# A change to a kernel

A Trainium2 kernel in raw Bass. Each change is traced through the code before it is run; then its result is given, and at the end why.

## The inputs

From the reference program:

~~~python
kernel_name = 'mk_xattn_ffn_d1_seqx_r8_fc46c3'
~~~

The reference program's inputs, by name, type and shape:

~~~text
x: float32 [32, 56, 512]
ctx_4096: float32 [32, 1500, 512]
L0_xattn_Wq: float32 [1536, 512]
L0_xattn_Wk: float32 [384, 512]
L0_xattn_Wv: float32 [384, 512]
L0_xattn_Wo: float32 [512, 1536]
L0_ffn_W_gate: float32 [512, 8]
L0_ffn_b_gate: float32 [8]
L0_ffn_W_e: float32 [8, 512, 512]
L0_ffn_b_e: float32 [8, 512]
~~~

## The kernel

This version passes the check below. Parts that the changes do not touch are left out, as marked.

~~~python
from contextlib import ExitStack
import concourse.bass as bass
from concourse import mybir
F32 = mybir.dt.float32
F32R = mybir.dt.float32r
U32 = mybir.dt.uint32
ALU = mybir.AluOpType
ACT = mybir.ActivationFunctionType
AX = mybir.AxisListType
P = 128
B, Q, D = 32, 56, 512
S = 1500
H, KV, HD = 16, 4, 96
G = H // KV
E = 8
EPS = 1e-5
SCALE = float(HD) ** -0.5
KT = D // P
ROWS = B * Q
SL = S + Q
GQ = G * Q
KD = KV * HD
HH = H * HD
PIECE = P - HD
KTILES = KD // P
CHUNKS = 3
CS = S // CHUNKS
HALVES_C = 2
KH = KT // HALVES_C
LOADS = CHUNKS * HALVES_C
RAW = 3
VT = 125
VTC = CS // VT
NVT = S // VT
GROUPS = 4
GR = ROWS // GROUPS
RT = 112
GT = GR // RT
MQ = HH // P
MK = MQ + KTILES
NOUT = MK + GT
WQP = HH // KD
# ... lines 43 to 50 stand in the diff
AHEAD = 3
PRING = 4
NPROJ = CHUNKS * KTILES + NVT
NHI = 2 * CHUNKS * KTILES + NVT
OT = ROWS // P
HT = HH // P
WOT = HT // LOADS
EARLY = 1
LATE = E - EARLY
SPLIT_TILES = (OT - 6, OT - 5)
RAW_E = 3
HEAD_PIECES = [(0, 0, 96, 0), (0, 96, 32, 1), (1, 0, 64, 1), (1, 64, 64, 2), (2, 0, 32, 2), (2, 32, 96, 3)]
ROW_LOADS = 16 * (1 + len(HEAD_PIECES))
START = 1
TERMS = ((0, 0), (0, 1), (1, 0))
def wait_apart(eng, sem, value, waited):
    eng.wait_ge(sem, value)
    eng.sem_inc(waited, 1)
def f(ap):
    return ap.bitcast(F32)
def load_ctx(sp, stream, io, b, n, first=False):
    if not (first and n < RAW):
        sp.wait_ge(stream["lo"], b * LOADS + n - RAW + 1)
    k = n % HALVES_C * KH
    sp.dma_start(stream["raw"][:, n % RAW], io["ctx"][b, n // HALVES_C, :, k:k + KH, :]).then_inc(stream["loaded"][n % RAW], 16)
def split(pool, stream, b, n, raw, parts):
    wait_apart(pool, stream["loaded"][n % RAW], b * 32 + n // RAW * 16 + 16, stream["waited"])
    hi, lo = parts
    pool.tensor_scalar(hi, raw, 1.0, 0.0, ALU.mult, ALU.add).then_inc(stream["hi"], 1)
    pool.wait_ge(stream["hi"], b * LOADS + n + 1)
    pool.tensor_tensor(lo, raw, f(hi), ALU.subtract).then_inc(stream["lo"], 1)
# ... lines 82 to 84 left out
def load_wo(sp, stream, io, n):
    sp.wait_ge(stream["lo"], B * LOADS + n - RAW + 1)
# ... lines 87 to 91 left out
def load_rows(sp, scratch, t, att, rz, loaded):
    cols = bass.ds(t * P, P)
    sp.dma_start(att, scratch["att"].rearrange("(k p) r -> p k r", p=P)[:, :, cols]).then_inc(loaded, 16)
    for k, p0, n, h in HEAD_PIECES:
        src = scratch["rz"][:, cols].rearrange("(a h) r -> h a r", h=4)[h:h + 1]
        sp.dma_start(rz[p0:p0 + n].rearrange("p (a k) r -> p a k r", k=3)[:, :, k, :],
                     src.broadcast_to([n, HT // 3, P])).then_inc(loaded, 16)
def load_normed(sp, scratch, early, t, s):
    sp.dma_start(early["xt"][:, s], scratch["xt"][t]).then_inc(early["tile_loaded"][s], 16)
    sp.dma_start(early["x1"][:, s], scratch["x1"][t]).then_inc(early["tile_loaded"][s], 16)
def project(nc, w, stream, io, scratch):
    with ExitStack() as ctx:
        sb = lambda name, shape, dt=F32: ctx.enter_context(nc.sbuf_tensor(name, shape, dt))
        sem = lambda name: ctx.enter_context(nc.semaphore(name))
        w_raw = sb("w_raw", [P, 2, KT, KD])
        wq = [sb(f"wq_{n}", [P, KT, HH], F32R) for n in ("hi", "lo")]
# ... lines 108 to 115 left out
        xt = [sb(f"xt_{n}", [P, KT, GR], F32R) for n in ("hi", "lo")]
        out = [sb(f"proj_out_{n}", [P, OSLOTS, GR], F32R) for n in ("hi", "lo")]
        pt = [ctx.enter_context(nc.psum_tensor(f"ps_xt{i}", [P, GR], F32)) for i in range(KT)]
        po = [ctx.enter_context(nc.psum_tensor(f"ps_out{i}", [P, GR], F32)) for i in range(OBANKS)]
# ... lines 120 to 123 left out
        consts = sem("consts_ready")
# ... lines 125 to 133 left out
        qk_d = [s.rearrange("m (g c) -> g m c", c=GR) for s in scratch["qk"]]
        v_d = [s.rearrange("(g t r) n -> g t r n", t=GT, r=RT) for s in scratch["v"]]
        cols = lambda i: slice(i * KD, (i + 1) * KD)
# ... lines 137 to 140 left out
        with nc.Block() as block:
# ... lines 142 to 176 left out
            def _(pool):
                pool.memset(eps[:], EPS).then_inc(consts, 1)
                pool.memset(ident[:], 0.0).then_inc(consts, 1)
                pool.wait_ge(consts, 2)
                pool.affine_select(out=ident[:], in_=ident[:], compare_op=ALU.not_equal, fill=1.0, base=0,
                                   pattern=[[-1, P]], channel_multiplier=1).then_inc(consts, 1)
# ... lines 183 to 185 left out
            def _(act):
# ... lines 187 to 189 left out
                def split_out(g, n):
                    act.wait_ge(out_done, START + g * NOUT + n + 1)
                    act.wait_ge(stored[n % OSLOTS], START + g * (32 * uses(n % OSLOTS)) + 32 * (n // OSLOTS))
                    R, N = (P, GR) if n < MK else (RT, KD)
                    act.copy(out[0][0:R, n % OSLOTS, 0:N], po[n % OBANKS][0:R, 0:N]).then_inc(out_hi, 1)
                def turn(g):
                    for k in range(KT):
# ... lines 197 to 199 left out
                        act.copy(xt[0][:, k, :], pt[k][:]).then_inc(xt_hi, 1)
                def split_w(i):
                    act.wait_ge(w_loaded[i % 2], 16 * (i // 2) + 16)
                    act.copy(w_to[i][0], w_raw[:, i % 2]).then_inc(w_hi, 1)
                act.wait_ge(consts, 3)
# ... lines 205 to 208 left out
                def group(g, more, first=False):
                    for n in range(NOUT):
                        split_out(g, n)
                        if first and n % KTILES == 1 and n // KTILES + 2 < len(w_to):
                            split_w(n // KTILES + 2)
# ... lines 214 to 222 left out
            def _(dve):
# ... lines 224 to 235 left out
                def norm(g):
# ... lines 237 to 240 left out
                    for t in range(GT):
                        dve.tensor_scalar(xn[:, t, :], x[:, t, :], mv[:, t, 0:1], rstd[:, t:t + 1],
                                          ALU.subtract, ALU.mult).then_inc(normed, 1)
                def split_out(g, n):
                    dve.wait_ge(out_hi, g * NOUT + n + 1)
                    R, N = (P, GR) if n < MK else (RT, KD)
                    dve.tensor_tensor(out[1][0:R, n % OSLOTS, 0:N], po[n % OBANKS][0:R, 0:N],
                                      f(out[0][0:R, n % OSLOTS, 0:N]), ALU.subtract).then_inc(out_lo, 1)
# ... lines 249 to 260 left out
                def group(g, more, first=False):
                    for n in range(NOUT):
                        split_out(g, n)
                        if first and n % KTILES == 1 and n // KTILES + 2 < len(w_to):
                            split_w(n // KTILES + 2)
# ... lines 266 to 276 left out
            def _(pe):
                for s in (turned, out_done):
                    pe.sem_inc(s, START)
                pe.wait_ge(consts, 3)
                def turn(g):
                    pe.wait_ge(normed, g * GT + GT)
                    pe.wait_ge(xt_lo, START + g * KT)
                    for k in range(KT):
                        for t in range(GT):
                            mm = pe.transpose(pt[k][:, t * RT:(t + 1) * RT], xn[:, t, k * P:(k + 1) * P], ident[0:RT, 0:RT])
                        mm.then_inc(turned, 1)
                def product(g, n):
                    pe.wait_ge(out_lo, START + g * NOUT + max(n - OBANKS + 1, 0))
                    last = 3 * KT - 1
                    for j in range(3 * KT):
# ... lines 292 to 294 left out
                        if n < MK:
                            stat = wq[a][:, k, n * P:(n + 1) * P] if n < MQ else w["wk"][a][:, k, (n - MQ) * P:(n - MQ + 1) * P]
                            mm = pe.matmul(po[n % OBANKS][:, :], stat, xt[b][:, k, :], start=(j == 0), stop=(j == last))
                        else:
                            t = n - MK
                            mm = pe.matmul(po[n % OBANKS][0:RT, 0:KD], xt[a][:, k, t * RT:(t + 1) * RT], w["wv"][b][:, k, :],
                                           start=(j == 0), stop=(j == last))
                    mm.then_inc(out_done, 1)
                def group(g, more):
                    for n in range(NOUT):
                        if n % KTILES == 0 and n <= MK:
                            pe.wait_ge(w_lo, n // KTILES + 1)
                        product(g, n)
                        if n == NOUT - 4 and more:
                            turn(g + 1)
                turn(0)
# ... lines 311 to 316 stand in the diff
        sem = lambda name: ctx.enter_context(nc.semaphore(name))
        ct = stream["parts"]
        kt = [sb("keys_hi", [HD, KV, SL], F32R), sb("keys_lo", [HD + 1, KV, SL], F32R)]
        vt_hi = sb("values_hi", [VT, NVT + 1, KV, HD + 1], F32R)
        vt_lo = sb("values_lo", [VT, NVT + 1, KV, HD], F32R)
# ... lines 322 to 332 stand in the diff
        pav = ctx.enter_context(nc.psum_tensor("ps_attended", [P, 2, 512], F32))
        ctx_lo = stream["lo"]
        qk_loaded, v_loaded = sem("qk_loaded"), sem("v_loaded")
        cleared = sem("ident_cleared")
        consts = sem("consts_ready_a")
# ... lines 338 to 344 stand in the diff
        o_copied, z_inverted = sem("o_copied"), sem("sums_inverted")
        stored = [sem(f"att_stored{i}") for i in range(2)]
        q_d = [s[0:HH].rearrange("(h d) (b q) -> b d h q", d=HD, q=Q) for s in scratch["qk"]]
        k_d = [s[HH:HH + KD].rearrange("(i r) (b q) -> b i r q", r=P, q=Q) for s in scratch["qk"]]
        att_d = scratch["att"].rearrange("(h d) (b q) -> b d h q", d=HD, q=Q)
        rz_d = scratch["rz"].rearrange("h (b q) -> b h q", q=Q)
        with nc.Block() as block:
            @block.sync
            def _(sp):
                for s in stored:
                    sp.sem_inc(s, START)
                def load_qk(b):
                    for i in range(2):
                        sp.dma_start(f(q[i][0:HD, :]).rearrange("d (h q) -> d h q", q=Q), q_d[i][b]).then_inc(qk_loaded, 16)
                        rows = k_d[i][b]
                        sp.dma_start(f(kt[i][0:HD, 0:KTILES, S:SL]),
                                     rows[:, 0:HD].rearrange("i r q -> r i q")).then_inc(qk_loaded, 16)
                        for j in range(KTILES):
                            sp.dma_start(f(kt[i][j * PIECE:(j + 1) * PIECE, KTILES, S:SL]),
                                         rows[j, HD:P]).then_inc(qk_loaded, 16)
                def load_v(b):
                    for i, dst in enumerate((vt_hi[0:Q, NVT, :, 0:HD], vt_lo[0:Q, NVT])):
                        sp.dma_start(f(dst), scratch["v"][i].rearrange("(b q) (h d) -> b q h d", q=Q, d=HD)[b]).then_inc(v_loaded, 16)
                def store_sums(b, h):
                    sp.wait_ge(z_inverted, START + b * H + (h + 1) * G)
                    sp.dma_start(rz_d[bass.ds(b, 1), h * G:(h + 1) * G, :],
                                 osb[HD:HD + 1, h % 2, :].rearrange("d (h q) -> d h q", q=Q)).then_inc(stored[h % 2], 16)
                def store(b, h):
                    sp.wait_ge(o_copied, START + b * KV + h + 1)
                    sp.dma_start(att_d[b, :, h * G:(h + 1) * G, :],
                                 osb[0:HD, h % 2, :].rearrange("d (h q) -> d h q", q=Q)).then_inc(stored[h % 2], 16)
# ... lines 376 to 389 stand in the diff
                for n in range(LOADS):
                    load_wo(sp, stream, io, n)
                for h in range(2):
                    store(B - 1, h)
                for i in range(2):
                    sp.wait_ge(stored[i], START + (B - 1) * 64 + 32)
                sp.wait_ge(stream["lo"], (B + 1) * LOADS)
                load_rows(sp, scratch, 0, *stream["first"], first_loaded)
                for h in range(2, KV):
                    store(B - 1, h)
                store_sums(B - 1, KV - 1)
                for i in range(2):
# ... lines 402 to 414 stand in the diff
                            pool.wait_ge(proj_done, (b - 1) * NPROJ + CHUNKS * KTILES + (n // HALVES_C + 1) * VTC)
                        split_ctx(pool, stream, b, n)
                pool.wait_ge(proj_done, B * NPROJ)
                for n in range(LOADS):
                    split_wo(pool, stream, n)
                pool.wait_ge(first_loaded, ROW_LOADS)
                pool.tensor_tensor(stream["first"][0], stream["first"][0], stream["first"][1], ALU.mult).then_inc(first_scaled, 1)
            @block.scalar
            def _(act):
                for s in (exp_done, o_copied):
                    act.sem_inc(s, START)
                def keys(b, c, i):
                    s = slice(c * CS, (c + 1) * CS)
                    n = c * KTILES + i
                    act.wait_ge(proj_done, b * NPROJ + n + 1)
                    act.copy(kt[0][0:HD, i, s], pproj[n % 2][0:HD, 0:CS]).then_inc(proj_hi, 1)
                    act.copy(kt[0][i * PIECE:(i + 1) * PIECE, KTILES, s], pproj[n % 2][HD:P, 0:CS]).then_inc(proj_hi, 1)
                def values(b, t):
                    n = CHUNKS * KTILES + t
                    act.wait_ge(proj_done, b * NPROJ + n + 1)
                    act.copy(vt_hi[:, t, :, 0:HD], pproj[n % 2][0:VT, 0:KD].rearrange("p (h d) -> p h d", d=HD)).then_inc(proj_hi, 1)
                def exp(b, u):
                    j = u % UNITS
                    R, N = (VT, 2 * GQ) if j < UNITS - 1 else (Q, GQ)
                    act.wait_ge(scores_done, b * NU + u + 1)
                    act.wait_ge(p_lo, START + b * NU + max(u - PRING + 1, 0))
                    act.activation(pr[0:R, u % PRING, 0:N], psc[0:R, u % SBANKS, 0:N], ACT.Exp, scale=SCALE).then_inc(exp_done, 1)
                def probs_hi(b, u):
                    j = u % UNITS
                    R, N = (VT, 2 * GQ) if j < UNITS - 1 else (Q, GQ)
                    act.wait_ge(exp_done, START + b * NU + u + 1)
                    act.wait_ge(pv_done, START + b * NU + max(u - PRING + 1, 0))
                    act.copy(prs[0][0:R, u % PRING, 0:N], pr[0:R, u % PRING, 0:N]).then_inc(p_hi, 1)
                def take_out(b, h):
                    act.wait_ge(pv_done, START + b * NU + (h + 1) * UNITS)
                    act.wait_ge(stored[h % 2], START + b * 64 + 32 * (h // 2))
                    act.copy(osb[0:HD, h % 2, :], pav[0:HD, h % 2, 0:GQ]).then_inc(o_copied, 1)
                with act.Fori(0, B) as b:
                    for c in range(CHUNKS):
                        for i in range(KTILES):
# ... lines 455 to 469 stand in the diff
                            take_out(b, u // UNITS - 1)
                    take_out(b, KV - 1)
            @block.vector
            def _(dve):
                for s in (p_lo, proj_lo, max_done, z_inverted):
                    dve.sem_inc(s, START)
                def keys(b, c, i):
                    s = slice(c * CS, (c + 1) * CS)
                    n = c * KTILES + i
                    dve.wait_ge(proj_hi, b * NHI + 2 * n + 1)
                    dve.tensor_tensor(kt[1][0:HD, i, s], pproj[n % 2][0:HD, 0:CS], f(kt[0][0:HD, i, s]), ALU.subtract)
                    piece = slice(i * PIECE, (i + 1) * PIECE)
                    dve.wait_ge(proj_hi, b * NHI + 2 * n + 2)
                    dve.tensor_tensor(kt[1][piece, KTILES, s], pproj[n % 2][HD:P, 0:CS], f(kt[0][piece, KTILES, s]),
                                      ALU.subtract).then_inc(proj_lo, 1)
                def values(b, t):
                    n = CHUNKS * KTILES + t
                    dve.wait_ge(proj_hi, b * NHI + NHI - NVT + t + 1)
                    dve.tensor_tensor(vt_lo[:, t], pproj[n % 2][0:VT, 0:KD].rearrange("p (h d) -> p h d", d=HD),
# ... lines 489 to 508 stand in the diff
                    dve.wait_ge(p_hi, b * NU + u + 1)
                    dve.tensor_tensor(prs[1][0:R, u % PRING, 0:N], pr[0:R, u % PRING, 0:N], f(prs[0][0:R, u % PRING, 0:N]),
                                      ALU.subtract).then_inc(p_lo, 1)
                def invert_sums(b, h, g):
                    dve.wait_ge(pv_done, START + b * NU + (h + 1) * UNITS)
                    dve.wait_ge(stored[h % 2], START + b * 64 + 32 * (h // 2))
                    s = slice(g * Q, (g + 1) * Q)
                    dve.reciprocal(osb[HD:HD + 1, h % 2, s], pav[HD:HD + 1, h % 2, s]).then_inc(z_inverted, 1)
                def batch(b, first=False):
                    for c in range(CHUNKS):
# ... lines 519 to 537 stand in the diff
                batch(0, first=True)
                with dve.Fori(1, B) as b:
                    batch(b)
                for g in range(G):
                    invert_sums(B - 1, KV - 1, g)
            @block.tensor
            def _(pe):
                pe.sem_inc(pv_done, START)
                def project_keys(b, c, i):
                    n = c * KTILES + i
                    if i == 0:
                        pe.wait_ge(ctx_lo, b * LOADS + (c + 1) * HALVES_C)
                    pe.wait_ge(proj_lo, START + b * NPROJ + max(n - 1, 0))
                    for j in range(3 * KT):
                        a, v = TERMS[j % 3]
                        mm = pe.matmul(pproj[n % 2][:, 0:CS], w["wk"][a][:, j // 3, i * P:(i + 1) * P], ct[v][:, c, j // 3, :],
                                       start=(j == 0), stop=(j == 3 * KT - 1))
                    mm.then_inc(proj_done, 1)
                def project_values(b, t, part):
                    n = CHUNKS * KTILES + t
                    if part == 0:
                        pe.wait_ge(proj_lo, START + b * NPROJ + n - 1)
                    s = slice(t % VTC * VT, (t % VTC + 1) * VT)
                    half = 3 * KT // 2
                    for j in range(part * half, part * half + half):
                        a, v = TERMS[j % 3]
                        mm = pe.matmul(pproj[n % 2][0:VT, 0:KD], ct[a][:, t // VTC, j // 3, s], w["wv"][v][:, j // 3, :],
                                       start=(j == 0), stop=(j == 3 * KT - 1))
                    if part == 1:
                        mm.then_inc(proj_done, 1)
                def max_scores(b, p):
# ... lines 569 to 588 stand in the diff
                        pe.wait_ge(max_done, START + b * PARTS + PARTS)
                    else:
                        pe.wait_ge(exp_done, START + b * NU + u - SBANKS + 1)
                    tiles = (2 * j, 2 * j + 1) if j < UNITS - 1 else (NVT,)
                    for n, t in enumerate(tiles):
                        s = slice(t * VT, min((t + 1) * VT, SL))
                        R = s.stop - s.start
                        o = psc[0:R, u % SBANKS, n * GQ:(n + 1) * GQ]
                        c = slice(h * GQ, (h + 1) * GQ)
# ... lines 598 to 604 stand in the diff
                    h, j = u // UNITS, u % UNITS
                    pe.wait_ge(p_lo, START + b * NU + u + 1)
                    if u == 0:
# ... lines 608 to 643 stand in the diff
def combine(nc, stream, early, io, scratch):
    with ExitStack() as ctx:
        sb = lambda name, shape, dt=F32: ctx.enter_context(nc.sbuf_tensor(name, shape, dt))
        sem = lambda name: ctx.enter_context(nc.semaphore(name))
        wg = sb("w_gate", [P, KT, E])
        bg = sb("b_gate", [1, E])
        ones = sb("ones_g", [1, P])
        ident = sb("ident_g", [P, P])
        iota_u = sb("iota_u", [P, E], mybir.dt.int32)
        iota = sb("iota_f", [P, E])
        eps = sb("eps_g", [P, 1])
        wo = stream["wo"]
        att, rz = ([first, sb(name, [P, HT, P])[:]] for first, name in zip(stream["first"], ("att", "inv_sums")))
        an = sb("att_scaled", [P, HT, P])
        ats = [sb(f"att_{n}", [P, 2, HT, P], F32R) for n in ("hi", "lo")]
# ... lines 659 to 667 left out
        po = [ctx.enter_context(nc.psum_tensor(f"ps_o{i}", [P, D], F32)) for i in range(2)]
        pt = ctx.enter_context(nc.psum_tensor("ps_t", [P, KT, P], F32))
# ... lines 670 to 672 left out
        small_loaded, consts = sem("small_loaded"), sem("consts_g")
# ... lines 674 to 686 left out
        with nc.Block() as block:
            @block.sync
            def _(sp):
                for s in stored:
                    sp.sem_inc(s, START)
                def load(t, s):
                    load_rows(sp, scratch, t, att[s], rz[s], loaded[s])
                def load_expert(j):
                    e, n = j // 2, j % 2
                    k = slice(n * KH, (n + 1) * KH)
# ... lines 697 to 702 left out
                def store(t, s):
                    sp.wait_ge(xt_done, t + 1)
                    sp.dma_start(scratch["xt"][t], xt[:, s]).then_inc(stored[s], 16)
                    sp.wait_ge(gate_done, t + 1)
                    sp.dma_start(scratch["x1"][t], x1[:, s]).then_inc(stored[s], 16)
# ... lines 708 to 713 left out
                def tile(t, s, more=True, first=False):
# ... lines 715 to 722 left out
                    if not first:
                        store(t - 1, 1 - s)
# ... lines 725 to 733 left out
                load_normed(sp, scratch, early, 0, 0)
                tile(OT - 1, 1, more=False)
                store(OT - 1, 1)
# ... lines 737 to 739 left out
            def _(pool):
                pool.memset(eps[:], EPS).then_inc(consts, 1)
                pool.memset(ones[:], 1.0).then_inc(consts, 1)
                pool.memset(ident[:], 0.0).then_inc(consts, 1)
                pool.iota(iota_u[:], pattern=[[1, E]], base=0, channel_multiplier=0).then_inc(consts, 1)
                pool.wait_ge(consts, 4)
                pool.affine_select(out=ident[:], in_=ident[:], compare_op=ALU.not_equal, fill=1.0, base=0,
                                   pattern=[[-1, P]], channel_multiplier=1).then_inc(consts, 1)
                pool.tensor_copy(iota[:], iota_u[:]).then_inc(consts, 1)
                pool.sem_inc(scaled, 1)
                def scale(i, s):
                    pool.wait_ge(loaded[s], (i + s) * ROW_LOADS)
                    pool.wait_ge(a_lo, START + 2 * i + s)
                    pool.tensor_tensor(an[:], att[s], rz[s], ALU.mult).then_inc(scaled, 1)
                def split_half(e, n):
                    k = slice(n * KH, (n + 1) * KH)
                    raw, (hi, lo) = early["raw"][:, 0, k], (p[:, e, k] for p in early["parts"])
                    wait_apart(pool, e_loaded[n], 16 * e + 16, waited_pool)
                    pool.tensor_scalar(hi, raw, 1.0, 0.0, ALU.mult, ALU.add).then_inc(e_hi, 1)
                    pool.wait_ge(e_hi, 2 * e + n + 1)
                    pool.tensor_tensor(lo, raw, f(hi), ALU.subtract).then_inc(e_lo, 1)
# ... lines 761 to 764 left out
                for n, t in enumerate(SPLIT_TILES):
# ... lines 766 to 771 left out
                hi, lo = (x[:, 0] for x in early["xs"])
                pool.tensor_scalar(hi, early["xt"][:, 0], 1.0, 0.0, ALU.mult, ALU.add).then_inc(first_hi, 1)
                pool.wait_ge(first_hi, 1)
                pool.tensor_tensor(lo, early["xt"][:, 0], f(hi), ALU.subtract).then_inc(first_lo, 1)
            @block.scalar
            def _(act):
                def split(t, s):
                    act.wait_ge(scaled, t + 1)
                    act.wait_ge(o_done, START + t - 1)
                    act.copy(ats[0][:, s], an[:]).then_inc(a_hi, 1)
# ... lines 782 to 784 left out
                def turn(t, s):
                    act.wait_ge(turned, START + t + 1)
                    act.wait_ge(stored[s], START + (t - s) * 16)
                    act.copy(xt[:, s], pt[:]).then_inc(xt_done, 1)
# ... lines 789 to 793 left out
                act.copy(ats[0][:, 0], att[0]).then_inc(a_hi, 1)
                split(1, 1)
                act.wait_ge(consts, 6)
# ... lines 797 to 802 left out
            def _(dve):
# ... lines 804 to 808 left out
                def norm(t, s):
# ... lines 810 to 821 left out
                    dve.tensor_scalar(xn[:], x1[:, s, 0:D], mv[:, 0:1], rstd[:], ALU.subtract, ALU.mult).then_inc(normed, 1)
                def gate(t, s):
# ... lines 824 to 832 left out
                    for n in range(2):
                        dve.tensor_scalar(sel[:, n, :], iota[:], topf[:, n:n + 1], 0.5, ALU.is_equal, ALU.mult).then_inc(sel_ready, 1)
# ... lines 835 to 843 left out
                dve.wait_ge(consts, 6)
# ... lines 845 to 850 left out
            def _(pe):
                for s in (o_done, turned):
                    pe.sem_inc(s, START)
                def turn(t):
                    pe.wait_ge(normed, t + 1)
                    for k in range(KT):
                        mm = pe.transpose(pt[:, k, :], xn[:, k * P:(k + 1) * P], ident[:])
                    mm.then_inc(turned, 1)
                def logits(t, s):
# ... lines 860 to 863 left out
                    pe.matmul(pg[:], ones[:], bg[:], start=False, stop=True).then_inc(g_done, 1)
                def output(t, s, first=False):
                    pe.wait_ge(a_lo, START + t + 1)
                    n = 3 * HT
                    for j in range(n):
                        mm = pe.matmul(po[s][:], ats[TERMS[j % 3][0]][:, s, j // 3, :], wo[TERMS[j % 3][1]][:, j // 3, :],
# ... lines 870 to 874 left out
                    mm.then_inc(o_done, 1)
                output(0, 0, first=True)
                pe.wait_ge(consts, 6)
# ... lines 878 to 884 left out
def experts(nc, stream, early, io, scratch, out_d):
    with ExitStack() as ctx:
        sb = lambda name, shape, dt=F32: ctx.enter_context(nc.sbuf_tensor(name, shape, dt))
        sem = lambda name: ctx.enter_context(nc.semaphore(name))
        BANKS, YRING = 4, 2
# ... lines 890 to 895 left out
        for n, home in enumerate(stream["wo"]):
# ... lines 897 to 908 left out
        po = [ctx.enter_context(nc.psum_tensor(f"ps_e{i}", [P, D], F32)) for i in range(BANKS)]
        pb = [ctx.enter_context(nc.psum_tensor(f"ps_bias{i}", [P, D], F32)) for i in range(BANKS)]
        b_moved = sem("be_moved")
        consts = sem("consts_e")
# ... lines 913 to 918 left out
        with nc.Block() as block:
            @block.sync
            def _(sp):
                for s in stored:
                    sp.sem_inc(s, START)
                def load(t, s):
                    load_normed(sp, scratch, early, t, s)
# ... lines 926 to 946 left out
            def _(pool):
                pool.memset(pick_f[:], 0.0).then_inc(consts, 1)
                for n in range(2):
                    pool.wait_ge(consts, n + 1)
                    pool.affine_select(out=pick_f[:], in_=pick_f[:], compare_op=ALU.not_equal, fill=1.0, base=-E * n,
                                       pattern=[[-1, E], [0, P]], channel_multiplier=1).then_inc(consts, 1)
            @block.scalar
            def _(act):
                def split(t, i, s):
                    act.wait_ge(loaded[s], i * 32 + 32)
                    act.copy(xs[0][:, s], xt[:, s]).then_inc(x_hi, 1)
                def split_w(e):
                    act.wait_ge(w_loaded[slot(e)], count(e))
                    act.copy(we[0][e], raws[slot(e)]).then_inc(w_hi, 1)
                act.sem_inc(x_hi, 1)
                act.wait_ge(b_loaded, 16)
                act.copy(be[0:E, :], be_raw[:]).then_inc(b_hi, 1)
                split_w(EARLY)
                split_w(EARLY + 1)
                def tile(i, s, more, first=False):
                    t = 2 * i + s
                    for e in range(E):
                        if first and e % BANKS == 0:
                            for n in range(e, e + BANKS):
                                act.wait_ge(spread, n + 1)
                                act.copy(bias[:, n, :], pb[n % BANKS][:]).then_inc(bias_ready, 1)
# ... lines 973 to 986 left out
            def _(dve):
# ... lines 988 to 999 left out
                dve.wait_ge(consts, 3)
                dve.tensor_copy(pick[:], pick_f[:]).then_inc(consts, 1)
# ... lines 1002 to 1030 left out
            def _(pe):
                def tile(i, s, first=False):
                    t = 2 * i + s
                    pe.wait_ge(x_lo, t + 1)
                    for e in range(E):
# ... lines 1036 to 1038 left out
                        for j in range(3 * KT):
                            a, v = TERMS[j % 3]
                            mm = pe.matmul(po[e % BANKS][:], xs[a][:, s, j // 3, :], we[v][e][:, j // 3, :],
                                           start=(j == 0), stop=(j == 3 * KT - 1))
                        mm.then_inc(e_done, 1)
                        if first and e % 3 == 0 and e // 3 < E // BANKS:
                            pe.wait_ge(b_moved, 16)
                            pe.wait_ge(consts, 4)
                            for n in range(e // 3 * BANKS, (e // 3 + 1) * BANKS):
                                if n >= BANKS:
                                    pe.wait_ge(bias_ready, n - BANKS + 1)
                                pe.matmul(pb[n % BANKS][:], pick[:, n, :], be[:], start=True, stop=True).then_inc(spread, 1)
                for s in range(2):
                    tile(0, s, first=(s == 0))
                with pe.Fori(1, OT // 2) as i:
                    for s in range(2):
                        tile(i, s)
def build(nc, io, out_d):
    scratch = {
        "qk": [nc.dram_tensor(f"qk_{n}", (HH + KD, ROWS), F32, kind="Internal").ap() for n in ("hi", "lo")],
# ... lines 1059 to 1064 stand in the diff
    scratch["xt"] = scratch["xt"].rearrange("t p (k r) -> t p k r", k=KT)
    with ExitStack() as ctx:
        parts = ctx.enter_context(nc.sbuf_tensor("parts", [P, 2, HT * D], F32R))
        wo = [parts[:, i].rearrange("p (t d) -> p t d", d=D) for i in range(2)]
        raw = ctx.enter_context(nc.sbuf_tensor("raw", [P, RAW, WOT * D], F32))
        sem = lambda name: ctx.enter_context(nc.semaphore(name))
        stream = {
            "raw_full": raw, "first": [raw[:].rearrange("p n c -> p (n c)")[:, i * HH:(i + 1) * HH]
                                       .rearrange("p (k r) -> p k r", r=P) for i in range(2)],
            "raw": raw[:, :, 0:KH * CS].rearrange("p n (k s) -> p n k s", s=CS), "wo": wo,
            "parts": [parts[:, i, 0:CHUNKS * KT * CS].rearrange("p (c k s) -> p c k s", c=CHUNKS, k=KT) for i in range(2)],
            "loaded": [sem(f"ctx_loaded{i}") for i in range(RAW)],
            "hi": sem("ctx_hi_ready"), "lo": sem("ctx_lo_ready"), "waited": sem("ctx_waited"),
        }
        with ExitStack() as inner:
            w = {name: [inner.enter_context(nc.sbuf_tensor(f"{name}_{n}", [P, KT, KD], F32R)) for n in ("hi", "lo")]
                 for name in ("wk", "wv")}
            project(nc, w, stream, io, scratch)
            attend(nc, w, stream, io, scratch)
        early = {
            "raw": ctx.enter_context(nc.sbuf_tensor("we_raw", [P, 2, KT, D], F32)),
            "parts": [ctx.enter_context(nc.sbuf_tensor(f"we_early_{n}", [P, EARLY, KT, D], F32R)) for n in ("hi", "lo")],
            "loaded": [sem(f"we_loaded{i}") for i in range(RAW_E)],
            "xt": ctx.enter_context(nc.sbuf_tensor("xt_e", [P, 2, KT, P], F32)),
            "xs": [ctx.enter_context(nc.sbuf_tensor(f"xs_{n}", [P, 2, KT, P], F32R)) for n in ("hi", "lo")],
            "x1": ctx.enter_context(nc.sbuf_tensor("x1_e", [P, 2, D + E], F32)),
            "be": ctx.enter_context(nc.sbuf_tensor("be_raw", [E, D], F32)), "be_loaded": sem("be_loaded"),
            "tile_loaded": [sem(f"tile_loaded{i}") for i in range(2)],
        }
        combine(nc, stream, early, io, scratch)
        experts(nc, stream, early, io, scratch, out_d)
def kernel(x, ctx_4096, L0_xattn_Wq, L0_xattn_Wk, L0_xattn_Wv, L0_xattn_Wo, L0_ffn_W_gate, L0_ffn_b_gate,
# ... lines 1097 to 1100 left out
    def stationary(w):
        return w.T.reshape(-1, P, w.shape[0]).transpose(1, 0, 2)
    wk = np.asarray(L0_xattn_Wk)
    last = wk[KTILES * HD:]
    wk_tiles = np.concatenate([part for i in range(KTILES)
                               for part in (wk[i * HD:(i + 1) * HD], last[i * PIECE:(i + 1) * PIECE])])
    arrays = {
        "x": np.asarray(x).reshape(ROWS, D),
        "ctx": np.asarray(ctx_4096).reshape(B, CHUNKS, CS, KT, P).transpose(0, 1, 4, 3, 2),
# ... lines 1110 to 1120 left out
    io = {k: nc.dram_tensor(f"in_{k}", v.shape, F32, kind="ExternalInput").ap() for k, v in arrays.items()}
    out_d = nc.dram_tensor("out", (ROWS, D), F32, kind="ExternalOutput").ap()
    build(nc, io, out_d)
    r = run_bass_kernel_spmd(nc, [{f"in_{k}": v for k, v in arrays.items()}], core_ids=[0])
    return r.results[0]["out"].reshape(B, Q, D)
~~~

## The check

Each version is built for the chip and then run in the instruction-level simulator with its race detector on. The run must end, and the outputs must be finite and agree with the reference within bounds. A version can fail by a data race, a semaphore race, a deadlock, NaN or inf, wrong values, a read of memory that it has not written, or a refusal by the build. The simulator fills memory that was never written with NaN and refuses most reads of bytes that still belong to an earlier tile.

## Change 1, to the kernel above

~~~diff
--- before.py
+++ after.py
@@ -43,8 +43,11 @@
 OSLOTS, OBANKS = 3, 4
 HALVES = 2 * KV
 HALF = GQ // 2
-MAXCOLS = [(0, 390), (780, 388)]
-PARTS = 2 * HALVES
+EDGE = (CHUNKS - 1) * CS
+ENDS = (SL - EDGE) // 2
+EARLY_PARTS = (CHUNKS - 1) * KV
+PARTS = EARLY_PARTS + HALVES
+READY = 7
 UNITS = 7
 NU = KV * UNITS
 SBANKS = 4
@@ -311,6 +314,9 @@
                 with pe.Fori(0, GROUPS - 1) as g:
                     group(g, True)
                 group(GROUPS - 1, False)
+def early_parts(c, i):
+    first = (c - 1) * KV
+    return [(0, 0), (first, first + 1), (first + 1, first + 3), (first + 3, first + 4)][i + 1 if c else 0]
 def attend(nc, w, stream, io, scratch):
     with ExitStack() as ctx:
         sb = lambda name, shape, dt=F32: ctx.enter_context(nc.sbuf_tensor(name, shape, dt))
@@ -322,11 +328,8 @@
         q = [sb("queries_hi", [HD + 1, KV * GQ], F32R), sb("queries_lo", [HD, KV * GQ], F32R)]
         pr = sb("probs", [VT, PRING, 2 * GQ])
         prs = [sb(f"probs_{n}", [VT, PRING, 2 * GQ], F32R) for n in ("hi", "lo")]
-        mpart = sb("max_parts", [HALF, HALVES, 2])
+        mpart = sb("max_parts", [HALF, HALVES, CHUNKS])
         mrow = sb("max_rows", [HALF, HALVES])
-        mdiag = prs[1][0:HALF, 0:2, 0:KV * HALF]
-        negident = sb("neg_ident", [HALF, HALF])
-        ones = sb("ones_a", [HALF, P], F32R)
         osb = sb("attended", [HD + 1, 2, GQ])
         pproj = [ctx.enter_context(nc.psum_tensor(f"ps_proj{i}", [P, 512], F32)) for i in range(2)]
         psc = ctx.enter_context(nc.psum_tensor("ps_scores", [P, SBANKS, 512], F32))
@@ -338,7 +341,7 @@
         proj_done = sem("proj_done")
         proj_hi, proj_lo = sem("proj_hi_ready"), sem("proj_lo_ready")
         maxmm_done, max_done = sem("max_scores_done"), sem("max_done")
-        mrow_done, mdiag_done, mb_done, mneg_done = sem("max_rows_done"), sem("max_diag_done"), sem("max_spread"), sem("max_in_queries")
+        mrow_done, max_stored, max_in_queries = sem("max_rows_done"), sem("max_stored"), sem("max_in_queries")
         scores_done, exp_done, p_hi, p_lo = sem("scores_done"), sem("exp_done"), sem("p_hi_ready"), sem("p_lo_ready")
         pv_done = sem("pv_done")
         first_loaded, first_scaled = sem("first_rows_loaded"), sem("first_rows_scaled")
@@ -376,14 +379,16 @@
                     if h < KV - 1:
                         store_sums(b, h)
                 load_qk(0)
+                sp.wait_ge(consts, 3)
                 load_v(0)
                 with sp.Fori(0, B - 1) as b:
                     for n in range(LOADS):
                         load_ctx(sp, stream, io, b + 1, n)
-                    for h in range(KV):
+                    for h in range(KV - 1):
                         store(b, h)
                     sp.wait_ge(scores_done, b * NU + NU)
                     load_qk(b + 1)
+                    store(b, KV - 1)
                     sp.wait_ge(pv_done, START + b * NU + NU)
                     load_v(b + 1)
                     store_sums(b, KV - 1)
@@ -402,13 +407,13 @@
                     sp.wait_ge(stored[i], START + B * KV // 2 * 32)
             @block.gpsimd
             def _(pool):
-                pool.memset(negident[:], 0.0).then_inc(cleared, 1)
-                pool.wait_ge(cleared, 1)
-                pool.affine_select(out=negident[:], in_=negident[:], compare_op=ALU.not_equal, fill=-1.0, base=0,
-                                   pattern=[[-1, HALF]], channel_multiplier=1).then_inc(consts, 1)
-                for n, ap in enumerate((ones[:], kt[1][HD:HD + 1], vt_hi[:, :, :, HD:HD + 1])):
+                pool.memset(f(vt_hi[:, NVT]), 0.0).then_inc(cleared, 1)
+                pool.memset(f(vt_lo[:, NVT]), 0.0).then_inc(cleared, 1)
+                pool.wait_ge(cleared, 2)
+                for n, (ap, value) in enumerate(((kt[1][HD:HD + 1], -1.0), (vt_hi[:, 0:NVT, :, HD:HD + 1], 1.0),
+                                                 (vt_hi[0:Q, NVT, :, HD:HD + 1], 1.0))):
+                    pool.memset(f(ap), value).then_inc(consts, 1)
                     pool.wait_ge(consts, n + 1)
-                    pool.memset(f(ap), 1.0).then_inc(consts, 1)
                 with pool.Fori(1, B) as b:
                     for n in range(LOADS):
                         if n % HALVES_C == 0:
@@ -455,15 +460,17 @@
                             keys(b, c, i)
                     for t in range(NVT):
                         values(b, t)
-                        if t == NVT - 2:
-                            exp(b, 0)
-                            probs_hi(b, 0)
-                            exp(b, 1)
-                        if t == NVT - 3:
-                            act.wait_ge(mb_done, b + 1)
-                            act.copy(q[0][HD:HD + 1, :], pav[HD:HD + 1, :, 0:KV * HALF]).then_inc(mneg_done, 1)
-                    probs_hi(b, 1)
-                    for u in range(2, NU):
+                        if t == READY - 3:
+                            act.wait_ge(mrow_done, b + 1)
+                            act.dma_start(scratch["max"].rearrange("h q -> q h"), mrow[:],
+                                          allow_slow_non_contiguous=True).then_inc(max_stored, 16)
+                        if t == READY - 2:
+                            act.wait_ge(max_stored, b * 16 + 16)
+                            act.dma_start(f(q[0][HD:HD + 1, :]), scratch["max"].rearrange("(o h) q -> o (h q)", o=1)).then_inc(max_in_queries, 16)
+                        if t >= READY:
+                            exp(b, t - READY)
+                            probs_hi(b, t - READY)
+                    for u in range(NVT - READY, NU):
                         exp(b, u)
                         probs_hi(b, u)
                         if u > UNITS and u % UNITS == AHEAD - 1:
@@ -489,20 +496,16 @@
                                       f(vt_hi[:, t, :, 0:HD]), ALU.subtract).then_inc(proj_lo, 1)
                 def part_max(b, p):
                     dve.wait_ge(maxmm_done, b * PARTS + p + 1)
-                    N = MAXCOLS[p % 2][1]
                     k = 2 * (p % 2)
-                    dve.tensor_reduce(mpart[:, p // 2, p % 2:p % 2 + 1], psc[0:HALF, k:k + 2, 0:N], AX.XY, ALU.max).then_inc(max_done, 1)
+                    if p < EARLY_PARTS:
+                        h = p % KV * 2
+                        dve.tensor_reduce(mpart[:, h:h + 2, p // KV:p // KV + 1], psc[0:HALF, k:k + 2, 0:CS], AX.X, ALU.max).then_inc(max_done, 1)
+                    else:
+                        h = p - EARLY_PARTS
+                        dve.tensor_reduce(mpart[:, h, CHUNKS - 1:CHUNKS], psc[0:HALF, k:k + 2, 0:ENDS], AX.XY, ALU.max).then_inc(max_done, 1)
                 def row_max(b):
-                    dve.wait_ge(consts, 4)
                     dve.wait_ge(max_done, START + b * PARTS + PARTS)
-                    dve.tensor_tensor(mrow[:], mpart[:, :, 0], mpart[:, :, 1], ALU.max).then_inc(mrow_done, 1)
-                    dve.wait_ge(mrow_done, b + 1)
-                    for i in range(2):
-                        shape = [HALF, KV, HALF]
-                        dve.tensor_tensor(mdiag[:, i, :].rearrange("p (a b) -> p a b", a=KV),
-                                          negident[:].unsqueeze(1).broadcast_to(shape),
-                                          mrow[:, i * KV:(i + 1) * KV].unsqueeze(2).broadcast_to(shape),
-                                          ALU.mult).then_inc(mdiag_done, 1)
+                    dve.tensor_reduce(mrow[:].unsqueeze(2), mpart[:], AX.X, ALU.max).then_inc(mrow_done, 1)
                 def probs_lo(b, u):
                     j = u % UNITS
                     R, N = (VT, 2 * GQ) if j < UNITS - 1 else (Q, GQ)
@@ -519,19 +522,22 @@
                         for i in range(KTILES):
                             keys(b, c, i)
                             n = c * KTILES + i
-                            if not first and 2 <= n < 2 + G:
-                                invert_sums(b - 1, KV - 1, n - 2)
+                            if not first and n < G:
+                                invert_sums(b - 1, KV - 1, n)
+                            for p in range(*early_parts(c, i)):
+                                part_max(b, p)
                     for t in range(NVT):
-                        if 2 * t < PARTS:
-                            part_max(b, 2 * t)
+                        p = EARLY_PARTS + 2 * t
+                        if p < PARTS:
+                            part_max(b, p)
                         values(b, t)
-                        if 2 * t < PARTS:
-                            part_max(b, 2 * t + 1)
-                        if 2 * t + 2 == PARTS:
+                        if p < PARTS:
+                            part_max(b, p + 1)
+                        if p + 2 == PARTS:
                             row_max(b)
-                        if t == NVT - 2:
-                            probs_lo(b, 0)
-                    for u in range(1, NU):
+                        if t > READY:
+                            probs_lo(b, t - READY - 1)
+                    for u in range(NVT - READY - 1, NU):
                         probs_lo(b, u)
                         if u > UNITS and 1 <= u % UNITS < 1 + G:
                             invert_sums(b, u // UNITS - 1, u % UNITS - 1)
@@ -569,20 +575,17 @@
                     if p == 0:
                         pe.wait_ge(qk_loaded, b * 160 + 160)
                         pe.wait_ge(exp_done, START + b * NU)
+                    if p % KV == 0 and p <= EARLY_PARTS:
+                        pe.wait_ge(proj_hi, b * NHI + (p // KV + 1) * 2 * KTILES)
                     pe.wait_ge(max_done, START + b * PARTS + max(p - 1, 0))
-                    h = p // 2
-                    first, N = MAXCOLS[p % 2]
                     for i in range(2):
-                        mm = pe.matmul(psc[0:HALF, 2 * (p % 2) + i, 0:N], q[0][0:HD, h * HALF:(h + 1) * HALF],
-                                       kt[0][:, h // 2, first + i * N:first + (i + 1) * N], start=True, stop=True)
+                        if p < EARLY_PARTS:
+                            h, s = p % KV * 2 + i, slice(p // KV * CS, (p // KV + 1) * CS)
+                        else:
+                            h, s = p - EARLY_PARTS, slice(EDGE + i * ENDS, EDGE + (i + 1) * ENDS)
+                        mm = pe.matmul(psc[0:HALF, 2 * (p % 2) + i, 0:s.stop - s.start], q[0][0:HD, h * HALF:(h + 1) * HALF],
+                                       kt[0][:, h // 2, s], start=True, stop=True)
                     mm.then_inc(maxmm_done, 1)
-                def spread_max(b):
-                    pe.wait_ge(mdiag_done, 2 * b + 2)
-                    pe.wait_ge(o_copied, START + b * KV)
-                    pe.wait_ge(z_inverted, START + b * H)
-                    for i in range(2):
-                        mm = pe.matmul(pav[:, i, 0:KV * HALF], ones[:], mdiag[:, i, :], start=True, stop=True)
-                    mm.then_inc(mb_done, 1)
                 def scores(b, u):
                     h, j = u // UNITS, u % UNITS
                     if u < SBANKS:
@@ -598,7 +601,7 @@
                         pe.matmul(o, kt[0][:, h, s], q[0][0:HD, c], start=True, stop=False)
                         pe.matmul(o, kt[0][:, h, s], q[1][:, c], start=False, stop=False)
                         if u == 0 and n == 0:
-                            pe.wait_ge(mneg_done, b + 1)
+                            pe.wait_ge(max_in_queries, b * 16 + 16)
                         mm = pe.matmul(o, kt[1][:, h, s], q[0][:, c], start=False, stop=True)
                     mm.then_inc(scores_done, 1)
                 def weigh(b, u):
@@ -608,36 +611,35 @@
                         pe.wait_ge(v_loaded, b * 32 + 32)
                     if h == 0 and j < UNITS - 1:
                         pe.wait_ge(proj_lo, START + b * NPROJ + CHUNKS * KTILES + 2 * j + 2)
-                    if j == 0 and h >= 2:
-                        pe.wait_ge(o_copied, START + b * KV + h - 1)
-                        pe.wait_ge(z_inverted, START + b * H + (h - 1) * G)
+                    if j == 0:
+                        pe.wait_ge(o_copied, START + b * KV + max(h - 1, 0))
+                        pe.wait_ge(z_inverted, START + b * H + max(h - 1, 0) * G)
                     tiles = (2 * j, 2 * j + 1) if j < UNITS - 1 else (NVT,)
                     for n, t in enumerate(tiles):
-                        R = VT if t < NVT else Q
                         c = slice(n * GQ, (n + 1) * GQ)
                         o = pav[0:HD + 1, h % 2, 0:GQ]
-                        hi, lo = (x[0:R, u % PRING, c] for x in prs)
-                        pe.matmul(o, vt_hi[0:R, t, h], hi, start=(t == 0), stop=False)
-                        pe.matmul(pav[0:HD, h % 2, 0:GQ], vt_lo[0:R, t, h], hi, start=False, stop=False)
-                        mm = pe.matmul(o, vt_hi[0:R, t, h], lo, start=False, stop=(t == NVT))
+                        hi, lo = (x[:, u % PRING, c] for x in prs)
+                        pe.matmul(o, vt_hi[:, t, h], hi, start=(t == 0), stop=False)
+                        pe.matmul(pav[0:HD, h % 2, 0:GQ], vt_lo[:, t, h], hi, start=False, stop=False)
+                        mm = pe.matmul(o, vt_hi[:, t, h], lo, start=False, stop=(t == NVT))
                     mm.then_inc(pv_done, 1)
                 with pe.Fori(0, B) as b:
                     for c in range(CHUNKS):
                         for i in range(KTILES):
                             project_keys(b, c, i)
+                            for p in range(*early_parts(c, i)):
+                                max_scores(b, p)
                     for t in range(NVT):
                         for part in range(2):
                             project_values(b, t, part)
-                            if 2 * t + part < PARTS:
-                                max_scores(b, 2 * t + part)
-                        if t == NVT - 3:
-                            spread_max(b)
-                        if t == NVT - 2:
-                            scores(b, 0)
-                            scores(b, 1)
-                    for u in range(2, AHEAD):
-                        scores(b, u)
-                    for u in range(NU):
+                            p = EARLY_PARTS + 2 * t + part
+                            if p < PARTS:
+                                max_scores(b, p)
+                        if t >= READY:
+                            scores(b, t - READY)
+                            if t - READY >= AHEAD:
+                                weigh(b, t - READY - AHEAD)
+                    for u in range(NVT - READY - AHEAD, NU):
                         if u + AHEAD < NU:
                             scores(b, u + AHEAD)
                         weigh(b, u)
@@ -1059,6 +1061,7 @@
         "v": [nc.dram_tensor(f"v_{n}", (ROWS, KD), F32, kind="Internal").ap() for n in ("hi", "lo")],
         "att": nc.dram_tensor("att_t", (HH, ROWS), F32, kind="Internal").ap(),
         "rz": nc.dram_tensor("inverse_sums", (H, ROWS), F32, kind="Internal").ap(),
+        "max": nc.dram_tensor("max_rows_t", (HALVES, HALF), F32, kind="Internal").ap(),
         "x1": nc.dram_tensor("x1_gate", (OT, P, D + E), F32, kind="Internal").ap(),
         "xt": nc.dram_tensor("xt_normed", (OT, P, KT * P), F32, kind="Internal").ap(),
     }
~~~

### Trace

1. The diff, in order.
- Constants: EDGE=1000, ENDS=278, EARLY_PARTS=8, PARTS=16, READY=7.
- `early_parts`: which max parts follow each key projection.
- Tensors: mpart becomes [112,8,3]; `mdiag`, `negident`, `ones` go. Semaphores `max_stored` and `max_in_queries` replace mdiag/mb/mneg.
- sync: `sp.wait_ge(consts, 3)` between load_qk(0) and load_v(0); store(b,3) moves behind load_qk(b+1).
- gpsimd: zero tile NVT of vt_hi and vt_lo; kt[1] row 96 = -1; ones columns in vt_hi.
- scalar: the row max goes through DRAM by two DMAs into q[0] row 96; exp starts at t=7.
- vector: part_max for early chunks; row_max by reduce, without `dve.wait_ge(consts, 4)`; invert_sums at n=0..3; probs_lo from t=8.
- tensor: early max_scores, spread_max removed, scores from t=7, weigh from t=10, full-height weigh operands.
- build: DRAM scratch "max" [8,112].

2. Part schedule. `early_parts` gives nothing for c=0; for c=1 it gives parts 0, 1-2, 3; for c=2 parts 4, 5-6, 7. Then t=0..3 give 8..15. PE and DVE use the same lists. Could p=0 read unfinished keys of chunk 0? It waits proj_hi at b*30+6, which is the six copies of n=0..2; p=4 waits 12, p=8 waits 18. Closed by `pe.wait_ge(proj_hi, b * NHI + (p // KV + 1) * 2 * KTILES)`.

3. psc banks. Part p uses banks 0,1 or 2,3 and waits max_done START+16b+p-1, so part p-2 has been reduced. At p=0, exp_done START+28b frees the banks from the previous batch. Does PE wait on a DVE that waits on PE? p=2 needs part 0, which DVE runs after keys n=3; PE projected n=3 before p=0. p=14 (t=3) needs parts 0..12, and DVE ran part 13 at t=2. No cycle here.

4. Shapes. Early: two halves h, h+1 over [112,2,500] reduced on X into [112,2,1], column p//4. Late: [112,2,278] on XY into column 2, columns 1000..1278 and 1278..1556, the query keys included. 2*278=556 covers the end exactly. row_max reads mpart after waiting its own max_done at 16, so same-engine visibility is covered.

5. The max round trip. mrow[q,h] goes to scratch[h,q], is read back as one row of 896 at column h*112+q, the column order of q. The scalar engine waits `max_stored` at b*16+16 before issuing the second DMA; this is the completion wait that the Trainium skill's DMA page asks for when one DMA reads what another wrote. Reuse in batch b+1: mrow and the DRAM row are rewritten only after maxmm_done, which PE raises after exp_done START+28(b+1); those exps follow scores that waited max_in_queries. That orders the reuse. The sign: kt[1] row 96 is -1 and q[0] row 96 is +max, so the product is -max, as before. A rounding of max is common to a query's keys and leaves the ratio alone.

6. Unit schedule. scores at t=7..11 are u=0..4; u=4 waits exp_done +1, given by exp(0) at scalar t=7. weigh(0) at t=10 needs p_lo +1, from vector t=8. probs_hi(4) needs pv_done +1, from weigh(0), before PE's t=11 work. Resumption points are exp 5, probs_lo 4, weigh 2, scores 5; none is skipped or repeated. Act waits mrow_done at t=4 and DVE sends it at t=3. No deadlock shows.

7. The sync reorder. load_qk(b+1) waits scores_done at 28b+28, after every reader of q and the S:SL keys. store(b,3) then waits take_out(b,3), which needs pv_done only from PE's batch b and stored[1] from head 1, already issued. store_sums(b,3) waits DVE's invert_sums at n=0..3 of the next batch, which need PE keys, not that store. It drains.

8. Full-height weigh. For j=6, prs rows 56..124 hold the earlier unit: u=6 slot 2 was written by u=2, u=13 slot 1 by u=9, u=20 slot 0 by u=16, u=27 slot 3 by u=23, all 125 rows and 448 columns. The weights in those rows are zero from the `cleared` memsets, so finite times zero. Tile NVT is zeroed, then its ones are set after `pool.wait_ge(cleared, 2)`, then load_v(0) follows `sp.wait_ge(consts, 3)`. weigh(0,0) waits v_loaded, so vt_hi and vt_lo constants are ordered before their first read.

9. The removed waits. spread_max carried o_copied START+4b and z_inverted START+16b; weigh now carries both for j==0 with max(h-1,0). The other removed wait is `dve.wait_ge(consts, 4)`, which led through mdiag_done and mb_done to mneg_done and PE. Who now orders the gpsimd write `(kt[1][HD:HD+1], -1.0)` before its first read?

10. The first read is scores(0,0): `pe.matmul(o, kt[1][:, h, s], q[0][:, c], ...)`, 97 rows, at t=7. PE's waits up to there in batch 0:
- qk_loaded 160: load_qk(0) is issued before the new consts wait.
- exp_done START: raised by scalar's sem_inc.
- proj_lo, max_done: vector. proj_hi: scalar.
- ctx_lo 2, 4, 6: attend's gpsimd loop runs `pool.Fori(1, B)`, so its increments are numbers 7 and up; the first six belong to earlier code.
- max_in_queries 16: a scalar DMA, behind mrow_done, behind vector, behind PE.
No printed scalar, vector or PE line waits on consts; only sync does. Its consequence, v_loaded, reaches PE at weigh(0,0), t=10, after scores(0,0) to scores(0,3).

11. Could another route carry it? `stored` is incremented by sync at its start, before the consts wait, and no unit before scores(0,0) waits for it. The gpsimd batch-1 splits raise stream lo beyond 6, which PE does not wait for in batch 0. The load_qk DMAs touch rows 0:96 only. So the write of row 96 and the read by PE have no chain between them. By time gpsimd likely finishes long before t=7, so values would probably be right; a detector that goes by semaphores still sees an unordered write and read.

12. Remaining places. The PAV bank reads by scalar (rows 0:96) and vector (row 96) lie in different quadrants. The new DMAs join SBUF and DRAM, and the scalar queue may issue them. Memory shrinks on chip.

13. Weighing: arithmetic, shapes and schedule hold up. The one fault is certain in the code on every schedule: the -1 row of kt[1] lost its ordering before scores(0,0) with the removed consts wait. The forecast is a data race on that SBUF row in batch 0.

Verdict before the run: it fails with a data race (chance of passing: 9 in 100).

### Result

The version failed with a data race.

~~~text
RaceCondition: Single-core race (core 0)
READ(keys_lo) without proper synchronization with prior op WRITE(keys_lo) which is Pool instruction #23, but this READ is only synchronized with Pool instructions through #20.
Prior Instruction I-1896 :  PL Memset wait:S[ident_cleared]>=2 out=[dt.float32@keys_lo_set+597504:[[6224, 1], [1, 6224]]] mode=Const constant=3212836864  update:S[consts_ready_a]++1
Current Instruction I-3331 :  PE Matmult wait:S[max_in_queries]>=R[PE_tmp_3328] out=[dt.float32@ps_scores_set:[[2048, 125], [1, 224]]] in=[dt.float32r@queries_hi_set:[[896, 97], [1, 224]], dt.float32r@keys_lo_set:[[6224, 97], [1, 125]]] start_tensor_calc=False stop_tensor_calc=True tile_size=(128, 128) tile_position=(0, 0) 
~~~

## Trying a fix

Steps 9 to 11 found it: Pool instruction #23 (I-1896), whose constant 3212836864 is -1.0, writes row 96 of `keys_lo`. The PE Matmult I-3331 reads 97 rows, synchronized with Pool only through #20. PE needs its own wait on `consts` before the loop.

~~~diff
--- before.py
+++ after.py
@@ -550,4 +550,5 @@
             def _(pe):
                 pe.sem_inc(pv_done, START)
+                pe.wait_ge(consts, 3)
                 def project_keys(b, c, i):
                     n = c * KTILES + i
~~~

The three memsets each raise `consts` by 1, and gpsimd issues them before its loop without waiting for PE, so the wait for 3 ends and orders the -1 row, and the ones columns too, before every read. No increment follows the third, so no semaphore race arises. No memory is added. The remaining risk is a second fault, hidden behind this one, in the full-height weigh or the DMA round trip of the maxima. Chance of passing: 85 in 100.

The patched version passed the check.

The run confirms that PE's own wait on `consts` removes the race and that no second fault stops the check; the patched version was not run on a chip. The patch cures the fault. It adds a little more order than needed: the count 3 also covers the ones columns of `vt_hi`, and PE's first key projections now wait behind all three memsets. No part of the change is given up. The try says that PE needs its own wait, which is stricter than the rule: by the printed code, a wait on `consts` kept in `row_max` would also reach PE, through `mrow_done`, `max_stored` and `max_in_queries`.

## Why change 1 failed

The rule is that, with no barrier in between, a constant written once still needs a semaphore chain from its writer to each other engine that reads it. The Trainium skill's overview says that engines run in parallel and meet only through semaphores, so the hazard is real on a chip too.

Before the change, `dve.wait_ge(consts, 4)` in `row_max` protected the row: `mdiag_done`, `mb_done` and `mneg_done` carried it on to PE.

The trace in hindsight. Steps 9 and 10 decided it: the removed `consts` wait was followed to PE's first read in `scores(0, 0)` at t=7, and the `v_loaded` route was shown to come only at t=10.

One phrase in step 10 is too narrow: "only sync does" leaves out gpsimd, which in `attend` runs `pool.wait_ge(consts, n + 1)` between its memsets; that wait gives PE no ordering. Step 9 speaks of one other removed wait, but the diff also takes out `dve.wait_ge(mrow_done, b + 1)`, PE's wait on `mdiag_done` and `act.wait_ge(mb_done, b + 1)`; the reads that these three directly guarded went with the diagonal, so the verdict does not change. In step 11 the timing is a guess that no run shows. The patched version's pass leaves no checker objection to the DMA round trip, the part schedule or the full-height `weigh`.

To carry over. When a change removes or replaces a block, list each wait in it and ask which later readers on other engines depended on that wait for a constant written once. Then confirm that another semaphore chain reaches the first such read.
